# Decoder with linear attention, FFN, selective-scan, cross-attention and expert layers

A Trainium2 kernel in raw Bass, and a series of changes to it. Each change is traced through the code, then its result is given.

The kernel runs five engine streams inside one block, with hand-written semaphores as the only order between them; runtime `Fori` loops walk layers and pairs of sequences. In the selective-scan part `mixer(p, q)` computes the scan of pair `p` together with the cross attention of pair `q`, split into 32 units per pair. For each unit the scalar engine writes a decay into one of three `dA` tiles with `Exp`, turns it into int16 steps in one of two `steps16` tiles, and writes the stepped value back into `dA`. Vector scans it into one of three `uh` tiles, and the tensor engine sums the states in PSUM. `act_step`, `da_ready`, `scan_done`, `hc_ready` and `ysum_done` carry running counts that order each reuse.

## The inputs

The reference program's inputs, by name, type and shape:

~~~text
x: float32 [8, 256, 256]
ctx_768: float32 [8, 256, 192]
L0_attn_Wq: float32 [4, 256, 256]
L0_attn_bq: float32 [4, 256]
L0_attn_Wk: float32 [4, 256, 256]
L0_attn_bk: float32 [4, 256]
L0_attn_Wv: float32 [4, 256, 256]
L0_attn_bv: float32 [4, 256]
L0_attn_Wo: float32 [4, 256, 256]
L0_attn_bo: float32 [4, 256]
L0_attn_W1: float32 [4, 256, 1024]
L0_attn_b1: float32 [4, 1024]
L0_attn_W2: float32 [4, 1024, 256]
L0_attn_b2: float32 [4, 256]
L0_attn_g1: float32 [4, 256]
L0_attn_be1: float32 [4, 256]
L0_attn_g2: float32 [4, 256]
L0_attn_be2: float32 [4, 256]
L0_attn_gf: float32 [256]
L0_attn_bef: float32 [256]
L0_xattn_Wv: float32 [128, 256]
L0_xattn_bv: float32 [128]
L0_xattn_Wt: float32 [128, 192]
L0_xattn_bt: float32 [128]
L0_ffn_gate_w: float32 [256, 8]
L0_ffn_w0: float32 [256, 256]
L0_ffn_b0: float32 [256]
L0_ffn_w1: float32 [256, 256]
L0_ffn_b1: float32 [256]
L1_attn_in_proj_w: float32 [1024, 256]
L1_attn_in_proj_b: float32 [1024]
L1_attn_conv_w: float32 [512, 1, 4]
L1_attn_conv_b: float32 [512]
L1_attn_x_proj_w: float32 [96, 512]
L1_attn_dt_proj_w: float32 [512, 64]
L1_attn_dt_proj_b: float32 [512]
L1_attn_out_proj_w: float32 [256, 512]
L1_attn_out_proj_b: float32 [256]
L1_attn_A_log: float32 [512, 16]
L1_attn_D: float32 [512]
L1_xattn_Wq: float32 [256, 512]
L1_xattn_Wk: float32 [192, 512]
L1_xattn_Wv: float32 [192, 512]
L1_xattn_Wo: float32 [512, 256]
L1_xattn_bo: float32 [256]
L1_ffn_Wr: float32 [256, 8]
L1_ffn_br: float32 [8]
L1_ffn_W1: float32 [8, 256, 1024]
L1_ffn_b1: float32 [8, 1024]
L1_ffn_W2: float32 [8, 1024, 256]
L1_ffn_b2: float32 [8, 256]
~~~

## The kernel

This version passes the check below. Parts that the changes do not touch are left out, as marked.

~~~python
import numpy as np
import concourse.bass as bass
from concourse import mybir
from contextlib import ExitStack
F32 = mybir.dt.float32
BF16 = mybir.dt.bfloat16
I32 = mybir.dt.int32
I16 = mybir.dt.int16
ALU = mybir.AluOpType
ACT = mybir.ActivationFunctionType
AX = mybir.AxisListType.X
P = 128
B, S, D = 8, 256, 256
N = B * S
NT = N // P
KC = D // P
PAIRS = B // 2
TT = 4
W = TT * P
L, H, HD, FF = 4, 16, 16, 1024
FM = FF // P
VA = 32
HB = P // VA
LN_EPS, ATT_EPS = 1e-5, 1e-6
HX, CT, E0 = 128, 192, 8
DI, NS, DTR, KCONV = 512, 16, 64, 4
BC = 2 * NS
IC = DI // P
NG = 2
UNITS = NS // NG * IC
QH, QD = 8, 64
QI = QH * QD
QC = QI // P
NE, EF, CAP = 8, 1024, N * 2 // 8
SIM_EPS = 1e-8
NORM_MIN = 1e-30
DECAY_TOP = 1.0 - 2.0 ** -15
DECAY_STEPS = 2.0 ** 15
DECAY_MID = DECAY_STEPS - 0.5 - 2.0 ** -9
SCALE = QD ** -0.5
ATTN_STEPS, FFN_STEPS = 9, 12
END_STEPS = 5
SSM_STEPS, CROSS_STEPS = 55, 22
ACT_STEPS = 2 * UNITS
CROSS_SLOTS = 36
C_ID, C_TRI, C_STRICT, C_ONES, C_BD = 0, 128, 256, 384, 512
C_EVEN = C_BD + KC * P
C_ODD, C_MHALF, C_SLOT = C_EVEN + 1, C_EVEN + 2, C_EVEN + 6
C_MID = C_SLOT + 8
C_ALL = C_MID + 1
def shape_constants():
    c = np.zeros((P, C_ALL), np.float32)
    i = np.arange(P)
    c[:, C_ID:C_ID + P] = np.eye(P)
    c[:, C_TRI:C_TRI + P] = i[None, :] >= i[:, None]
    c[:, C_STRICT:C_STRICT + P] = i[None, :] > i[:, None]
    c[:, C_ONES:C_ONES + P] = 1.0
    c[:, C_BD:C_BD + KC * P] = (i // HD)[:, None] == (np.arange(KC * P) // VA)[None, :]
    c[:, C_EVEN] = (i // HD) % 2 == 0
    c[:, C_MID] = DECAY_MID
    c[:, C_ODD] = (i // HD) % 2 == 1
    c[:, C_MHALF:C_MHALF + 4] = -0.5
    c[:, C_SLOT:C_SLOT + 8] = 512.0 * np.arange(8)
    return c
class Steps:
    def __init__(self, eng, sem):
        self.eng, self.sem, self.base, self.n = eng, sem, 0, 0
    def loop(self, it, per):
        self.enter()
        self.per = per
        self.at(it * per)
    def enter(self):
        self.start = self.base + self.n
    def at(self, done):
        self.base, self.n = self.start + done, 0
    def end_loop(self, times):
        assert self.n == self.per, (self.n, self.per)
        self.base, self.n = self.start + times * self.per, 0
    def mark(self, ins):
        self.n += 1
        ins.then_inc(self.sem, 1)
        return self.base + self.n
    def passed(self, count):
        self.eng.wait_ge(self.sem, count)
    def after(self, ins):
        self.passed(self.mark(ins))
    def apart(self, ins):
        self.n += 1
        ins.then_inc(self.sem, 1)
        hold(self.eng, self.sem, self.base + self.n)
def hold(eng, sem, value):
    eng.wait_ge(sem, value)
    eng.sem_inc(HELD[0], 1)
HELD = [None]
def attention_and_ffn(eng, body):
    body(0, (0, 0), None)
    with eng.Fori(0, L - 1) as l:
        with eng.Fori(0, PAIRS - 1) as p:
            body(l * PAIRS + p + 1, (l, p + 1), (l, p))
        body(l * PAIRS + PAIRS, (l + 1, 0), (l, PAIRS - 1))
    with eng.Fori(0, PAIRS - 1) as p:
        body((L - 1) * PAIRS + p + 1, (L - 1, p + 1), (L - 1, p), p)
    body(L * PAIRS, None, (L - 1, PAIRS - 1), PAIRS - 1)
def ssm_and_cross(eng, body):
    body(0, None)
    with eng.Fori(0, PAIRS - 1) as q:
        body(q + 1, q)
    body(None, PAIRS - 1)
class Arena:
    def __init__(self, tile, at):
        self.tile, self.at, self.top = tile, at, at
    def __call__(self, *shape, rows=P):
        n = int(np.prod(shape))
        part = self.tile[0:rows, self.at:self.at + n]
        self.at += n
        if len(shape) == 2:
            part = part.rearrange("p (a b) -> p a b", a=shape[0])
        elif len(shape) == 3:
            part = part.rearrange("p (a b c) -> p a b c", a=shape[0], b=shape[1])
        return part
def decoder(nc, t, out):
    ctx = ExitStack()
    def sem(name):
        return ctx.enter_context(nc.semaphore(name))
    ts = bass.ts
    ARENA = 51 * 1024 + 576
    arena = ctx.enter_context(nc.sbuf_tensor("arena", [P, ARENA], F32))
# ... lines 128 to 137 left out
    PHASE = keep.at
# ... lines 139 to 157 left out
    EARLY = ARENA - (4 * HX + KC * E0 + KC * 2 * D + KC * 2 * DI + IC * (DTR + BC) + DI + IC * D + KC * NE
# ... lines 159 to 171 left out
    acol = a(IC, NS)
    assert a.at == ARENA and layers_top <= EARLY, (a.at, layers_top, EARLY)
    a = Arena(arena, PHASE)
    w_q, w_k, w_v, w_o = a(KC, QI), a(2, QI), a(2, QI), a(QC, D)
    xc, xn, xnT = a(TT, D), a(TT, D), a(KC, W)
    ctxT = a(2, W)
    STAGE = a.at
# ... lines 179 to 184 left out
    dtr, bc = a(W), a(W)
    steps16 = [one.bitcast(I16).rearrange("p (n t) -> p n t", n=NG) for one in (dtr, bc)]
    dtr, bc = dtr[0:DTR, :], bc[0:BC, :]
    late = a.at
    Bs, Cs = zip(*((a(NG, W), a(NG, W)) for _ in range(2)))
    units_at = a.at
    dA, uh = [a(NG, W) for _ in range(2)], [a(NG, W) for _ in range(2)]
    dA.append(a(NG, W))
    uh.append(xn.rearrange("p t d -> p (t d)").rearrange("p (n t) -> p n t", n=NG))
    def chunks_at(at):
        return arena[:, at:at + IC * W].rearrange("p (c t) -> p c t", c=IC)
    xpad = arena[:, units_at:units_at + IC * 2 * (S + KCONV - 1)].rearrange("p (c s t) -> p c s t", c=IC, s=2)
    soft_e, soft_l, soft_d, soft_r = chunks_at(units_at), chunks_at(units_at + IC * W), dtx, chunks_at(late + 2 * NG * W)
    xr, xrT = uh[0].rearrange("p n (t d) -> p (n t) d", d=D), dA[0]
    qT, kT, vv = a(QC, W), a(QC, W), a(TT, QI)
    mx, nm, sm = a(4, 2), a(4, 2), a(TT, QH)
# ... lines 201 to 216 left out
    rows_to = nc.dram_tensor("rows_to_experts", (NE * CAP, D), F32, kind="Internal").ap()
    bc_rows = nc.dram_tensor("bc_rows", (BC, W), F32, kind="Internal").ap()
    rows_back = nc.dram_tensor("rows_from_experts", (NE * CAP, D), F32, kind="Internal").ap()
    pa = [ctx.enter_context(nc.psum_tensor(f"pa{i}", [P, 512], F32)) for i in range(4)]
    pt = [ctx.enter_context(nc.psum_tensor(f"pt{i}", [P, 512], F32)) for i in range(2)]
    po = [ctx.enter_context(nc.psum_tensor(f"po{i}", [P, 512], F32)) for i in range(2)]
# ... lines 223 to 237 left out
    num_out, numT_done = sem("num_out"), sem("numT_done")
    wo_done, r1_ready, y_ready, yb_ready = sem("wo_done"), sem("r1_ready"), sem("y_ready"), sem("yb_ready")
    up_done, gelu_ready, down_done, down_out = sem("up_done"), sem("gelu_ready"), sem("down_done"), sem("down_out")
    zero_ready, zeroed = sem("zero_ready"), sem("zeroed")
    out_done = sem("out_done")
    w_cross_in = sem("w_cross_in")
    w_in_2, ctx_in, a_exp, a_ready = sem("w_in_2"), sem("ctx_in"), sem("a_exp"), sem("a_ready")
    xn_ready, xc_ready, x_kept, xf_kept = sem("xn_ready"), sem("xc_ready"), sem("x_kept"), sem("xf_kept")
    tr2_done, tr2_out = sem("tr2_done"), sem("tr2_out")
    vt_done, vt_ready, nrm_done, nrm_ready, dots_done = (sem(n) for n in ("vt_done", "vt_ready", "nrm_done", "nrm_ready", "dots_done"))
    gate_done, gl_ready, ge_ready, pair_done, eb_ready, sil_ready = (
        sem(n) for n in ("gate_done", "gl_ready", "ge_ready", "pair_done", "eb_ready", "sil_ready"))
    in_done, in_out, conv_ready, xs_ready, xp_done, xp_out = (
        sem(n) for n in ("in_done", "in_out", "conv_ready", "xs_ready", "xp_done", "xp_out"))
    dtp_done, soft_ready, dt_ready, bc_kept = (sem(n) for n in ("dtp_done", "soft_ready", "dt_ready", "bc_kept"))
    rows_in, starts_ready = [sem(f"rows_in{j}") for j in range(2)], sem("starts_ready")
    da_ready, scan_done, hc_ready, ysum_done, yg_ready, proj_done = (
        sem(n) for n in ("da_ready", "scan_done", "hc_ready", "ysum_done", "yg_ready", "proj_done"))
    qkv_done, qkv_out, s2_done, nm_ready, pexp_ready = (sem(n) for n in ("qkv_done", "qkv_out", "s2_done", "nm_ready", "pexp_ready"))
    pT_done, pT_out, av2_done, at2_ready, wo2_done = (sem(n) for n in ("pT_done", "pT_out", "av2_done", "at2_ready", "wo2_done"))
    route_done, wo2_out = sem("route_done"), sem("wo2_out")
    lost_ready, corrected = sem("lost_ready"), sem("corrected")
    u_ready, dtx_ready = sem("u_ready"), sem("dtx_ready")
    at2T_done, at2T_out = sem("at2T_done"), sem("at2T_out")
    xr_ready, xrT_done, xrT_out = sem("xr_ready"), sem("xrT_done"), sem("xrT_out")
    soft_e_ready, soft_u_ready, abs_ready, relu_ready = sem("soft_e_ready"), sem("soft_u_ready"), sem("abs_ready"), sem("relu_ready")
    logits_ready, sel_ready, rank_done, lt_ready, gexp_ready, places_ready = (
        sem(n) for n in ("logits_ready", "sel_ready", "rank_done", "lt_ready", "gexp_ready", "places_ready"))
    scattered, tr3_done, tr3_out, up3_done, gelu3_ready = (sem(n) for n in ("scattered", "tr3_done", "tr3_out", "up3_done", "gelu3_ready"))
    we_in, xg_in, down3_done, ye_ready, ye_kept = ([sem(f"{n}{j}") for j in range(2)] for n in ("we_in", "xg_in", "down3_done", "ye_ready", "ye_kept"))
    back_in, final_ready = [sem(f"back_in{p}") for p in range(PAIRS)], sem("final_ready")
    HELD[0] = sem("held")
    V_BV, V_BO, V_G1, V_BE1, V_B2, V_G2, V_BE2 = range(7)
    LAYERS_DONE = 2 * PAIRS * (L + 1)
    W2_IN, CROSS_W_IN = 16 * 13, 16 * 6
    GROUPS = PAIRS + 4 * L * PAIRS + PAIRS
    TR2, XN = 8, 4
    def row(i, n):
        return vecs[:, i, :].unsqueeze(1).broadcast_to([P, n, D])
    def two(tile, s):
        return tile[:, 2 * s:2 * s + 2, :]
    block = ctx.enter_context(nc.Block())
    @block.sync
    def _(sp):
        sp.dma_start(const, t["consts"]).then_inc(const_in, 16)
        for p in range(PAIRS):
            sp.dma_start(xst[:, TT * p:TT * p + TT, :],
                         t["x"][p * W:(p + 1) * W, :].rearrange("(t p) d -> p t d", p=P)).then_inc(x_in[p], 16)
        def layer_weights(l, first):
            def after(sem, per_pair):
                if not first:
                    sp.wait_ge(sem, l * PAIRS * per_pair)
            after(v_done, 2)
            for tile, name in ((wq, "L0_attn_Wq"), (wk, "L0_attn_Wk"), (wv, "L0_attn_Wv")):
                sp.dma_start(tile, t[name][l].rearrange("(k p) n -> p k n", p=P)).then_inc(qkv_w_in, 16)
            after(kf_ready, KC)
            sp.dma_start(qkb, t["qk_bias"][l]).then_inc(qkv_w_in, 16)
# ... lines 295 to 320 left out
        sp.dma_start(rows2, t["rows2"].partition_broadcast(P)).then_inc(w_in_2, 16)
        with sp.Fori(1, L) as l:
            layer_weights(l, False)
        sp.wait_ge(h_ready, LAYERS_DONE)
# ... lines 325 to 329 left out
        def context(p):
            sp.dma_start(ctxT[:, 0, :], t["ctxT"][0:P, ts(p, W)]).then_inc(ctx_in, 16)
            sp.dma_start(ctxT[0:CT - P, 1, :], t["ctxT"][P:CT, ts(p, W)]).then_inc(ctx_in, 16)
        def spread_rows(p, again):
            if again:
                for j in range(2):
                    sp.wait_ge(rows_in[j], 128 * p)
            sp.wait_ge(xp_out, 2 * p + 2)
            sp.dma_start(bc_rows, bc).then_inc(bc_kept, 16)
            sp.wait_ge(bc_kept, 16 * p + 16)
            for g in range(NS // NG):
                if g == 1:
                    sp.wait_ge(corrected, p + 1)
                    sp.wait_ge(dtx_ready, 2 * p + 1)
                if g >= 2:
                    sp.wait_ge(hc_ready, UNITS * p + IC * (g - 1))
                for first, tile in ((0, Bs[g % 2]), (NS, Cs[g % 2])):
                    sp.dma_start(tile, bc_rows[first + g * NG:first + g * NG + NG, :].partition_broadcast(P)).then_inc(rows_in[g % 2], 16)
        context(0)
        spread_rows(0, False)
        for p in range(1, PAIRS):
            sp.wait_ge(qkv_done, 12 * p - 4)
            context(p)
            spread_rows(p, True)
        sp.wait_ge(logits_ready, PAIRS)
        for first in (True, False):
            if first:
                loads = ExitStack()
                q = 0
            else:
                loads = sp.Fori(1, NE // 2)
            with loads as at:
                q = 0 if first else at
                for j in range(2):
                    if not first:
                        sp.wait_ge(ye_ready[j], 2 * q)
# ... lines 366 to 369 left out
                    sp.dma_start(b2e[j], t["L1_ffn_b2"][e].partition_broadcast(P)).then_inc(we_in[j], 16)
                    if first and j == 0:
                        sp.wait_ge(scattered, 16 * 2 * NT)
                    sp.dma_start(xg[j], rows_to[ts(e, CAP), :].rearrange("(t p) d -> p t d", p=P)).then_inc(xg_in[j], 16)
# ... lines 374 to 376 left out
        sp.wait_ge(out_done, 16 * PAIRS)
    @block.gpsimd
    def _(pool):
        step = Steps(pool, pool_step)
        def deviations(n, c, k):
            hold(pool, var_ready, n)
            step.apart(nc.gpsimd.tensor_scalar(ve[:, c:c + k], mv[:, c:c + k, 1], LN_EPS, None, ALU.add))
            nc.gpsimd.tensor_tensor(rstd[:, c:c + k], ve[:, c:c + k], mhalf[:, 0:k], ALU.pow).then_inc(rstd_ready, 1)
        nc.gpsimd.memset(zero, 0.0).then_inc(zero_ready, 1)
        hold(pool, const_in, 16)
        step.enter()
        deviations(1, 0, TT)
        pool.wait_ge(h_ready, 2)
        nc.gpsimd.tensor_copy(hbuf, hst[:, 0:TT, :]).then_inc(hbuf_ready, 1)
        with pool.Fori(1, PAIRS) as p:
            step.at(p)
            deviations(p + 1, 0, TT)
        step.at(PAIRS)
        step.enter()
        def layer(n, attn, ffn, end=None):
            m = n - 1
            if attn:
                la, p = attn
            if attn and ffn:
                hold(pool, h_ready, 2 * n + 2)
                hold(pool, tr_done, 6 * m + 2)
                nc.gpsimd.tensor_copy(hbuf, hst[:, ts(p, TT), :]).then_inc(hbuf_ready, 1)
            if ffn:
                groups = 4 * m if end is None else 4 * m + end
# ... lines 406 to 409 left out
            if attn:
                hold(pool, bvo_in, 16 * la + 16)
                if ffn:
                    hold(pool, r1_ready, 2 * m + 2)
                nc.gpsimd.tensor_tensor(xb, hst[:, ts(p, TT), :], row(V_BO, TT), ALU.add).then_inc(xb_ready, 1)
            if ffn:
                hold(pool, ln2_in, 16 * lf + 16)
                for s in range(2):
                    hold(pool, y_ready, 2 * m + s + 1)
                    nc.gpsimd.tensor_tensor(two(yb, s), two(y, s), row(V_B2, 2), ALU.add).then_inc(yb_ready, 1)
                for s in range(2):
                    deviations(PAIRS + groups + 2 + s + 1, 2 * s, 2)
                if end is not None:
                    deviations(PAIRS + groups + 5, 0, TT)
        attention_and_ffn(pool, layer)
        step.at(L * PAIRS * 4 + PAIRS)
        pool.sem_inc(x_kept, 1)
        pool.sem_inc(xf_kept, 1)
        step.enter()
        def mixer(p, q):
            groups = 0 if q is None else 5 * q + 4
            step.at(groups if q is None else groups + q + 1)
            if p is not None:
                for k in range(4):
                    if k == 3:
                        half = slice(IC // 2, IC)
                        hold(pool, lost_ready, p + 1)
                        step.apart(nc.gpsimd.tensor_tensor(soft_e[:, half], soft_e[:, half], soft_r[:, half], ALU.mult))
                        nc.gpsimd.tensor_tensor(dt[:, half], dt[:, half], soft_e[:, half], ALU.add).then_inc(corrected, 1)
                        hold(pool, dt_ready, 2 * p + 2)
                        for one in dA:
                            nc.gpsimd.memset(one.rearrange("p n (s t) -> p (n s) t", s=2)[:, :, 0], 0.0).then_inc(starts_ready, 1)
                    deviations(GROUPS + groups + k + 1, 0, TT)
                hold(pool, xc_ready, p + 1)
                nc.gpsimd.tensor_copy(xst[:, ts(p, TT), :], xc).then_inc(x_kept, 1)
            if q is not None:
                deviations(GROUPS + groups + (5 if p is not None else 1), 0, TT)
                hold(pool, xr_ready, q + 1)
                nc.gpsimd.tensor_copy(hst[:, ts(q, TT), :], xr).then_inc(xf_kept, 1)
        ssm_and_cross(pool, mixer)
        pool.wait_ge(zeroed, 16 * 4)
        pool.wait_ge(places_ready, 1)
        pool.wait_ge(xf_kept, PAIRS + 1)
        for i in range(NT):
            for k in range(2):
                nc.gpsimd.indirect_dma_start(
                    out=rows_to, out_offset=bass.IndirectOffsetOnAxis(ap=into[k][:, i:i + 1], axis=0), in_=hst[:, i, :], in_offset=None,
                    bounds_check=NE * CAP - 1, oob_is_err=False).then_inc(scattered, 16)
        with pool.Fori(0, NE // 2) as q:
            for j in range(2):
                hold(pool, ye_ready[j], 2 * q + 2)
                nc.gpsimd.dma_start(rows_back[ts(2 * q + j, CAP), :].rearrange("(t p) d -> p t d", p=P), ye[j]).then_inc(ye_kept[j], 16)
        for j in range(2):
            pool.wait_ge(ye_kept[j], 16 * (NE // 2))
        for i in range(NT):
            for k in range(2):
                nc.gpsimd.indirect_dma_start(
                    out=back[:, 2 * i + k, :], out_offset=None, in_=rows_back,
                    in_offset=bass.IndirectOffsetOnAxis(ap=outof[k][:, i:i + 1], axis=0),
                    bounds_check=NE * CAP - 1, oob_is_err=False).then_inc(back_in[i // TT], 16)
    @block.scalar
    def _(act):
        def layer(n, attn, ffn, end=None):
            m = n - 1
            def evacuate(k, dst, src):
                act.wait_ge(tr_done, 6 * n + k + 1)
                nc.scalar.copy(dst, src).then_inc(tr_out, 1)
# ... lines 477 to 487 left out
            for half in range(2):
                if ffn:
                    for i in range(FM // 2 * half, FM // 2 * (half + 1)):
                        act.wait_ge(up_done, FM * m + i + 1)
                        nc.scalar.activation(gT[:, i, :], pa[i % 4][:, :], ACT.Gelu, bias=b1[:, i:i + 1]).then_inc(gelu_ready, 1)
                if attn and half == 0:
                    for s in range(2):
                        evacuate(2 + s, ktok[:, s, :], pt[s][:, 0:D])
            def weighed(tile):
                act.wait_ge(av_done, 4 * n + tile + 1)
                nc.scalar.copy(num[tile % 2], po[tile % 2][:, :].rearrange("p (b q) -> p b q", b=H // HB)).then_inc(num_out, 1)
            def attention_evacuated(s):
                evacuate(4 + s, attT[:, :, s * S:(s + 1) * S], pt[s][:, :].rearrange("p (k t) -> p k t", k=KC))
# ... lines 501 to 510 left out
                attention_evacuated(1)
        attention_and_ffn(act, layer)
        a_ = nc.scalar.activation
        step = Steps(act, act_step)
        act.wait_ge(w_in_2, W2_IN)
        a_(acol, acol, ACT.Exp).then_inc(a_exp, 1)
        step.enter()
        def mixer(p, q):
            def input_transposed(k):
                for s in range(2):
                    act.wait_ge(tr2_done, TR2 * p + k + s + 1)
                    nc.scalar.copy(xnT[:, :, s * S:(s + 1) * S], pt[s][:, :].rearrange("p (k t) -> p k t", k=KC)).then_inc(tr2_out, 1)
            def gated(c):
                act.wait_ge(in_done, 8 * p + IC + c + 1)
                a_(zs[:, c, :], gate_banks[c][:, :], ACT.Silu, bias=in_b[:, IC + c:IC + c + 1]).then_inc(in_out, 1)
            def past_start(tile):
                return tile.rearrange("p n (s t) -> p (n s) t", s=2)[:, :, 1:]
            def decay_exp(i):
                g, c = i // IC, i % IC
                if i < IC:
                    act.wait_ge(dt_ready, 2 * p + 1 + i // 2)
                if i == 1:
                    act.wait_ge(corrected, p + 1)
                if i >= len(dA):
                    act.wait_ge(scan_done, UNITS * p + i - len(dA) + 1)
                for n in range(NG):
                    last = a_(past_start(dA[i % len(dA)])[:, 2 * n:2 * n + 2, :], dt[:, c, :].rearrange("p (s t) -> p s t", s=2)[:, :, 1:],
                              ACT.Exp, scale=acol[:, c, NG * g + n:NG * g + n + 1])
                return step.mark(last)
            def decay_steps(i, exped):
                step.passed(exped)
                if i == 1:
                    act.wait_ge(bc_kept, 16 * p + 16)
                if i >= 2:
                    act.wait_ge(da_ready, UNITS * p + i - 1)
                return step.mark(a_(past_start(steps16[i % 2]), past_start(dA[i % len(dA)]), ACT.Relu, scale=-DECAY_STEPS, bias=const[:, C_MID:C_MID + 1]))
            def decay_value(i, stepped):
                step.passed(stepped)
                a_(past_start(dA[i % len(dA)]), past_start(steps16[i % 2]), ACT.Copy, scale=-1.0 / DECAY_STEPS, bias=DECAY_TOP).then_inc(da_ready, 1)
            def projected(first, end):
                for r in range(first, end):
                    act.wait_ge(qkv_done, 12 * p + r + 1)
                    bank = (pt[r % 2], pa[2 + r % 2], pa[r % 4])[r // 4]
                    nc.scalar.copy((kT, vv, qT)[r // 4][:, r % 4, :], bank[:, :]).then_inc(qkv_out, 1)
            def cross(i):
                if i % 2 == 0 and 1 <= i // 2 <= 16:
                    u = i // 2 - 1
                    tile, h0 = u // 4, 4 * (u % 4 // 2) + u % 2
                    act.wait_ge(nm_ready, 16 * q + u + 1)
                    if u >= 2:
                        act.wait_ge(pT_done, 16 * q + u - 1)
                    for b in range(2):
                        last = a_(pexp[u % 2][:, b, :], bank_score[:, b * S:(b + 1) * S], ACT.Exp, bias=nm[:, u % 4, b:b + 1], scale=SCALE,
                                  accum_out=sm[:, tile, h0 + 2 * b:h0 + 2 * b + 1])
                    last.then_inc(pexp_ready, 1)
                if i % 2 == 1 and 0 <= (i - 3) // 2 < 16:
                    u = (i - 3) // 2
                    act.wait_ge(pT_done, 16 * q + u + 1)
                    if u >= 2:
                        act.wait_ge(av2_done, 16 * q + u - 1)
                    nc.scalar.copy(pT[u % 2], bank_tr[:, :].rearrange("p (b i) -> p b i", b=4)).then_inc(pT_out, 1)
                if i % 8 == 3 and i >= 11:
                    act.wait_ge(at2T_done, 4 * q + (i - 11) // 8 + 1)
                    nc.scalar.copy(at2T, bank_tr[:, :].rearrange("p (k t) -> p k t", k=QC)).then_inc(at2T_out, 1)
            if p is not None:
                step.at(ACT_STEPS * p)
                for k, (i, full, square, norm, of) in enumerate(((1, tT, tsq, tn, pa[3][:, :]), (0, vT, vsq, vn, pa[2][:, 0:TT]))):
                    if k:
                        input_transposed(0)
                    act.wait_ge(vt_done, 2 * p + k + 1)
                    a_(full, pa[i][:, :], ACT.Identity, bias=sim_b[:, i:i + 1]).then_inc(vt_ready, 1)
                    a_(square, pa[i][:, :], ACT.Square, bias=sim_b[:, i:i + 1]).then_inc(vt_ready, 1)
                    act.wait_ge(nrm_done, 2 * p + k + 1)
                    a_(norm, of, ACT.Sqrt).then_inc(nrm_ready, 1)
                input_transposed(2)
                act.wait_ge(gl_ready, p + 1)
                a_(lg, lg, ACT.Exp).then_inc(ge_ready, 1)
                for i in range(TT):
                    act.wait_ge(eb_ready, TT * p + i + 1)
                    a_(eb[:, i, :], eb[:, i, :], ACT.Silu).then_inc(sil_ready, 1)
                input_transposed(4)
                if q is not None:
                    act.wait_ge(xf_kept, q + 1)
                for c in range(IC):
                    act.wait_ge(in_done, 8 * p + c + 1)
                    a_(xpad[:, c, :, 3:3 + S], pa[c][:, :].rearrange("p (s t) -> p s t", s=2), ACT.Identity,
                       bias=in_b[:, c:c + 1]).then_inc(in_out, 1)
                for c in range(IC):
                    act.wait_ge(conv_ready, IC * p + c + 1)
                    a_(xs[:, c, :], xs[:, c, :], ACT.Silu).then_inc(xs_ready, 1)
                    if c < IC - 1:
                        gated(c)
                act.wait_ge(xp_done, 2 * p + 1)
                nc.scalar.copy(dtr, pa[0][0:DTR, :]).then_inc(xp_out, 1)
                act.wait_ge(xp_done, 2 * p + 2)
                nc.scalar.copy(bc, pt[1][0:BC, :]).then_inc(xp_out, 1)
                gated(IC - 1)
                for c in range(IC):
                    act.wait_ge(dtp_done, IC * p + c + 1)
                    a_(soft_e[:, c, :], pa[c][:, :], ACT.Abs, bias=dt_b[:, c:c + 1]).then_inc(abs_ready, 1)
                act.wait_ge(abs_ready, IC * p + IC)
                halves = [slice(0, IC // 2), slice(IC // 2, IC)]
                for half in halves:
                    a_(soft_e[:, half], soft_e[:, half], ACT.Exp, scale=-1.0).then_inc(soft_e_ready, 1)
                for k, half in enumerate(halves):
                    act.wait_ge(soft_u_ready, 2 * p + k + 1)
                    a_(soft_l[:, half], soft_d[:, half], ACT.Ln).then_inc(soft_ready, 1)
                stepped = decay_steps(0, decay_exp(0))
            for i in range(CROSS_SLOTS):
                if p is not None and i == UNITS + 2:
                    projected(0, 4)
                if p is not None and i < UNITS:
                    if i + 1 < UNITS:
                        exped = decay_exp(i + 1)
                    decay_value(i, stepped)
                    if i + 1 < UNITS:
                        stepped = decay_steps(i + 1, exped)
                if q is not None:
                    cross(i)
            if p is not None:
                projected(4, 8)
                input_transposed(6)
                projected(8, 12)
            if q is not None:
                for s in range(2):
                    act.wait_ge(xrT_done, 2 * q + s + 1)
                    nc.scalar.copy(xrT[:, :, s * S:(s + 1) * S], pt[s][:, :].rearrange("p (k t) -> p k t", k=KC)).then_inc(xrT_out, 1)
        ssm_and_cross(act, mixer)
        act.wait_ge(lt_ready, 1)
        a_(gexp, gexp, ACT.Exp).then_inc(gexp_ready, 1)
        with act.Fori(0, NE // 2) as q:
            for j in range(2):
                for s in range(2):
                    act.wait_ge(tr3_done, 4 * q + 2 * j + s + 1)
                    nc.scalar.copy(xgT[:, :, s * S:(s + 1) * S], pt[s][:, :].rearrange("p (k t) -> p k t", k=KC)).then_inc(tr3_out, 1)
                act.wait_ge(we_in[j], 64 * q + 64)
                for m in range(EF // P):
                    act.wait_ge(up3_done, 16 * q + 8 * j + m + 1)
                    a_(gTe[:, m, :], pa[m % 4][:, :], ACT.Gelu, bias=b1e[j][:, m:m + 1]).then_inc(gelu3_ready, 1)
    @block.vector
    def _(dve):
        step = Steps(dve, dve_step)
        v = nc.vector
        def normalise(n, c, src, dst):
            for i, one in enumerate(src):
                last = v.bn_stats(out=stats[:, c + i, :], in_=one)
            step.apart(last)
            for i in range(len(src)):
                last = v.bn_aggr(out=mv[:, c + i, :], in_=stats[:, c + i, :])
            last.then_inc(var_ready, 1)
            dve.wait_ge(rstd_ready, n)
            for i, one in enumerate(src):
                last = v.tensor_scalar(dst[i], one, mv[:, c + i, 0:1], rstd[:, c + i:c + i + 1], ALU.subtract, ALU.mult)
            return last
        step.after(v.memset(vaug, 0.0))
        step.after(v.memset(vaug[:, :, :, HD], 1.0))
        dve.wait_ge(const_in, 16)
        step.enter()
        def first_rows(p):
            step.at(p)
            at = [bass.ds(p * TT + i, 1) for i in range(TT)]
            normalise(p + 1, 0, [xst[:, j, :].rearrange("p a d -> p (a d)") for j in at],
                      [hst[:, j, :].rearrange("p a d -> p (a d)") for j in at]).then_inc(h_ready, 2)
        dve.wait_ge(x_in[0], 16)
        first_rows(0)
        for p in range(1, PAIRS):
            dve.wait_ge(x_in[p], 16)
        with dve.Fori(1, PAIRS) as p:
            first_rows(p)
        step.at(PAIRS)
        step.enter()
        def layer(n, attn, ffn, end=None):
# ... lines 683 to 685 left out
            def statistics(s, rows):
                for i in (2 * s, 2 * s + 1):
                    last = v.bn_stats(out=stats[:, i, :], in_=rows[:, i, :])
                step.apart(last)
                for i in (2 * s, 2 * s + 1):
                    last = v.bn_aggr(out=mv[:, i, :], in_=stats[:, i, :])
                last.then_inc(var_ready, 1)
            def scaled(group, s, rows, dst, gamma):
                dve.wait_ge(rstd_ready, PAIRS + 4 * m + ended + group + 1)
                for i in (2 * s, 2 * s + 1):
                    last = v.tensor_scalar(dst[:, i, :], rows[:, i, :], mv[:, i, 0:1], rstd[:, i:i + 1], ALU.subtract, ALU.mult)
                step.after(last)
                step.after(v.tensor_tensor(two(dst, s), two(dst, s), row(gamma, 2), ALU.mult))
# ... lines 699 to 713 left out
            if attn:
# ... lines 715 to 725 left out
                dve.wait_ge(kf_ready, KC * n + KC)
                v.tensor_scalar(kE, kf, const[:, C_EVEN:C_EVEN + 1], None, ALU.mult).then_inc(keo_ready, 1)
                v.tensor_scalar(kO, kf, const[:, C_ODD:C_ODD + 1], None, ALU.mult).then_inc(keo_ready, 1)
                dve.wait_ge(bvo_in, 16 * la + 16)
                for s in range(2):
# ... lines 731 to 740 left out
            def mask_scores(tile):
                if tile >= 2:
                    dve.wait_ge(av_done, 4 * n + tile - 1)
                for g in range(4):
                    i = 4 * tile + g
                    dve.wait_ge(sc_done, 16 * n + i + 1)
                    v.tensor_tensor(scm[:, i % 8, :, :], pa[g][:, :].rearrange("p (h q) -> p h q", h=4),
                                    tri.unsqueeze(1).broadcast_to([P, 4, P]), ALU.mult).then_inc(scm_ready, 1)
            def divide(tile):
                dve.wait_ge(numT_done, 4 * n + tile + 1)
                num = pt[tile % 2][:, :].rearrange("p (h e) -> p h e", h=H)
                step.after(v.tensor_scalar(den[:, tile, :], num[:, :, HD], ATT_EPS, None, ALU.add))
                step.after(v.reciprocal(den[:, tile, :], den[:, tile, :]))
                v.tensor_tensor(att[:, tile, :].rearrange("p (h e) -> p h e", h=H), num[:, :, 0:HD],
                                den[:, tile, :].unsqueeze(2).broadcast_to([P, H, HD]), ALU.mult).then_inc(att_ready, 1)
            def ffn_residual(s):
                dve.wait_ge(down_done, 2 * m + s + 1)
                dve.wait_ge(yb_ready, 2 * m + s + 1)
                v.tensor_tensor(two(r1, s), po[s][:, :].rearrange("p (t d) -> p t d", t=2), two(yb, s), ALU.add).then_inc(down_out, 1)
                dve.wait_ge(down_out, 2 * m + s + 1)
                statistics(s, r1)
            def ffn_normalised(s):
                scaled(2 + s, s, r1, r1, V_G2)
                v.tensor_tensor(hst[:, bass.ds(pf * TT + 2 * s, 2), :], two(r1, s), row(V_BE2, 2), ALU.add).then_inc(h_ready, 1)
# ... lines 765 to 803 left out
        def mixer(p, q):
            step.at((SSM_STEPS * p if p is not None else SSM_STEPS * PAIRS) + (CROSS_STEPS * q if q is not None else 0))
            xct, xnt = [xc[:, i, :] for i in range(TT)], [xn[:, i, :] for i in range(TT)]
            def wide(r, n):
                return r.unsqueeze(1).broadcast_to([P, n, r.shape[1]])
            groups = GROUPS + (0 if q is None else 5 * q + 4)
            def normalised(k):
                normalise(groups + k, 0, xct, xnt).then_inc(xn_ready, 1)
            def cross(i):
                if i % 2 == 0 and i // 2 < 16:
                    u = i // 2
                    dve.wait_ge(s2_done, 16 * q + u + 1)
                    step.after(v.tensor_reduce(mx[:, u % 4, :], bank_score[:, :].rearrange("p (b j) -> p b j", b=2), AX, ALU.max))
                    v.tensor_scalar(nm[:, u % 4, :], mx[:, u % 4, :], -SCALE, None, ALU.mult).then_inc(nm_ready, 1)
                if i % 8 == 0 and i >= 8:
                    tile = i // 8 - 1
                    dve.wait_ge(av2_done, 16 * q + 4 * tile + 4)
                    step.after(v.reciprocal(sm[:, tile, :], sm[:, tile, :]))
                    v.tensor_tensor(at2.rearrange("p (h d) -> p h d", h=QH), bank_av[:, :].rearrange("p (h d) -> p h d", h=QH),
                                    sm[:, tile, :].unsqueeze(2).broadcast_to([P, QH, QD]), ALU.mult).then_inc(at2_ready, 1)
                if i % 8 == 3 and i >= 11:
                    tile = (i - 11) // 8
                    row_of = xst[:, bass.ds(q * TT + tile, 1), :].rearrange("p a d -> p (a d)")
                    dve.wait_ge(wo2_done, 4 * q + tile + 1)
                    if tile == 0:
                        dve.wait_ge(x_kept, q + 2)
                    v.tensor_tensor(row_of, bank_score[:, 0:D], row_of, ALU.add).then_inc(wo2_out, 1)
            def drive(i):
                g, c = i // IC, i % IC
                if c == 0:
                    dve.wait_ge(rows_in[g % 2], 32 * (4 * p + g // 2 + 1))
                if i >= len(uh):
                    dve.wait_ge(ysum_done, UNITS * p + i - len(uh) + 1)
                v.tensor_tensor(uh[i % len(uh)], dtx[:, c, :].unsqueeze(1).broadcast_to([P, NG, W]), Bs[g % 2], ALU.mult).then_inc(u_ready, 1)
            def unit(i):
                g, c = i // IC, i % IC
                decay, h = dA[i % len(dA)], uh[i % len(uh)]
                flat = "p n t -> p (n t)"
                dve.wait_ge(da_ready, UNITS * p + i + 1)
                dve.wait_ge(u_ready, UNITS * p + i + 1)
                v.tensor_tensor_scan(h.rearrange(flat), decay.rearrange(flat), h.rearrange(flat), 0.0, ALU.mult, ALU.add).then_inc(scan_done, 1)
                if q is not None and i:
                    cross(i - 1)
                if i + 1 < UNITS:
                    drive(i + 1)
                dve.wait_ge(scan_done, UNITS * p + i + 1)
                v.tensor_tensor(h, h, Cs[g % 2], ALU.mult).then_inc(hc_ready, 1)
            if p is not None:
# ... lines 852 to 937 left out
            if p is not None:
                dve.wait_ge(dtx_ready, 2 * p + 2)
                dve.wait_ge(starts_ready, len(dA) * (p + 1))
                drive(0)
            for i in range(UNITS):
# ... lines 943 to 948 left out
            if p is not None:
                for c in range(IC):
                    dve.wait_ge(ysum_done, UNITS * p + UNITS - IC + c + 1)
                    step.after(v.scalar_tensor_tensor(dtx[:, c, :], xs[:, c, :], skip[:, c:c + 1], pa[c][:, :], ALU.mult, ALU.add))
                    v.tensor_tensor(dtx[:, c, :], dtx[:, c, :], zs[:, c, :], ALU.mult).then_inc(yg_ready, 1)
# ... lines 954 to 974 left out
        def each(row):
            return row.unsqueeze(2).broadcast_to([P, NT, NE])
# ... lines 977 to 1030 left out
    def _(pe):
        mm = nc.tensor.matmul
        def transposed(dst, src):
            return nc.tensor.transpose(dst, src, ident)
# ... lines 1035 to 1065 left out
            def weighed_transposed(tile):
                pe.wait_ge(num_out, 4 * n + tile + 1)
                if tile == 2:
                    pe.wait_ge(tr_out, 6 * n + 5)
                for b in range(H // HB):
                    last = transposed(pt[tile % 2][:, ts(b, P)], num[tile % 2][:, b, :])
                last.then_inc(numT_done, 1)
            def attention_transposed(s):
                pe.wait_ge(att_ready, 4 * n + 2 * s + 2)
                for k in range(KC):
                    for i in range(2):
                        last = transposed(pt[s][:, ts(2 * k + i, P)], att[:, 2 * s + i, ts(k, P)])
                last.then_inc(tr_done, 1)
            def project(s):
                pe.wait_ge(tr_out, 6 * n + 4 + s + 1)
                pe.wait_ge(scm_ready, 16 * n + 13 + s)
                for i in range(2):
                    for k in range(KC):
                        last = mm(pa[s][:, ts(i, D)], attT[:, k, ts(2 * s + i, P)], wo[:, k, :], start=k == 0, stop=k == KC - 1)
                last.then_inc(wo_done, 1)
# ... lines 1086 to 1184 left out
        def mixer(p, q):
            def input_transposed(k, n):
                pe.wait_ge(xn_ready, XN * p + n)
                for s in range(2):
                    if k:
                        pe.wait_ge(tr2_out, TR2 * p + k + s - 1)
                    for c in range(KC):
                        for i in range(2):
                            last = transposed(pt[s][:, ts(2 * c + i, P)], xn[:, 2 * s + i, ts(c, P)])
                    last.then_inc(tr2_done, 1)
                pe.wait_ge(tr2_out, TR2 * p + k + 2)
            def state_sum(i):
                g, c = i // IC, i % IC
                pe.wait_ge(hc_ready, UNITS * p + i + 1)
                for n in range(NG):
                    last = mm(pa[c][:, :], ident, uh[i % len(uh)][:, n, :], start=g == 0 and n == 0, stop=g == NS // NG - 1 and n == NG - 1)
                last.then_inc(ysum_done, 1)
# ... lines 1202 to 1249 left out
            def cross_scores(i):
                if i % 2 == 0 and i // 2 < 16:
                    scores2(i // 2)
            def cross(i):
                if i % 2 == 1 and i // 2 < 16:
                    weights_transposed(i // 2)
                if i % 2 == 0 and 1 <= i // 2 <= 16:
                    weigh2(i // 2 - 1)
                if i % 8 == 2 and i >= 10:
                    tile = i // 8 - 1
                    pe.wait_ge(at2_ready, 4 * q + tile + 1)
                    pe.wait_ge(pT_out, 16 * q + min(4 * tile + 5, 16))
                    for c in range(QC):
                        last = transposed(bank_tr[:, ts(c, P)], at2[:, ts(c, P)])
                    last.then_inc(at2T_done, 1)
                if i % 8 == 3 and i >= 11:
                    tile = i // 8 - 1
                    pe.wait_ge(at2T_out, 4 * q + tile + 1)
                    pe.wait_ge(pexp_ready, 16 * q + min(4 * tile + 6, 16))
                    for c in range(QC):
                        last = mm(bank_score[:, 0:D], at2T[:, c, :], w_o[:, c, :], start=c == 0, stop=c == QC - 1)
                    last.then_inc(wo2_done, 1)
# ... lines 1272 to 1440 left out
def kernel(**inputs):
# ... lines 1442 to 1445 left out
    aps = {k: nc.dram_tensor("in_" + k, a.shape, F32, kind="ExternalInput").ap() for k, a in arrays.items()}
    out = nc.dram_tensor("out", (N, D), F32, kind="ExternalOutput").ap()
# ... lines 1448 to 1451 left out
~~~

## The check

Each version is built for the chip and then run in the instruction-level simulator with its race detector on. The run must end, and the outputs must be finite and agree with the reference within bounds. A version can fail by a data race (a PSUM bank conflict among them), a semaphore race, a deadlock, NaN or inf, wrong values, a read of memory that it has not written, or a refusal by the build. The simulator fills memory that was never written with NaN and refuses most reads of bytes that still belong to an earlier tile.

## Change 1, to the kernel above

~~~diff
--- before.py
+++ after.py
@@ -41,7 +41,7 @@
 ATTN_STEPS, FFN_STEPS = 9, 12
 END_STEPS = 5
 SSM_STEPS, CROSS_STEPS = 55, 22
-ACT_STEPS = 2 * UNITS
+ACT_STEPS = UNITS
 CROSS_SLOTS = 36
 C_ID, C_TRI, C_STRICT, C_ONES, C_BD = 0, 128, 256, 384, 512
 C_EVEN = C_BD + KC * P
~~~

The change halves `ACT_STEPS` from `2 * UNITS` to `UNITS`, so the scalar engine's `step.at(ACT_STEPS * p)` starts each pair after the first at a different base count. Two things are to be checked: whether `ACT_STEPS` equals the number of `step.mark` calls that one pair makes on `act_step`, and whether each `step.passed` before a read of `dA` or `steps16` waits for that tile's own write in every pair.

`decay_exp` ends with `return step.mark(last)` and `decay_steps` ends with `return step.mark(...)`. Each runs once for every one of the `UNITS` = 8 × 4 = 32 units: unit 0 before the slot loop, units 1 to 31 inside it. One pair therefore raises `act_step` by 64, while `step.at(ACT_STEPS * p)` now advances the base by only 32.

In pair 0 the base is 0 and each `step.passed` waits for its own write. When that pair ends, `act_step` stands at 64. In pair 1 the base is 32, so `decay_exp(0)` returns 33, and `step.passed(exped)` in `decay_steps` waits for a count that pair 0 has already exceeded.

The Relu of unit 0 then reads `dA[0]` directly behind the two `Exp` activations that write it. For unit 0 no other wait stands between them. The Trainium skill's ScalarE page states that back-to-back ACTIVATEs overlap, so queue order does not complete the write before the read. The read of `dA[0]` in pair 1 races with the `Exp`.

Verdict: it fails with a data race.

Result: the version failed with a data race.

~~~text
RaceCondition: Single-core race (core 0)
READ(arena) without proper synchronization with prior op WRITE(arena) which is Activation instruction #606, but this READ is only synchronized with Activation instructions through #604.
Prior Instruction I-1980 : ACT Activation wait:S[dt_ready]>=R[Activation_tmp_1869] out=[dt.float32@arena_set+30648:[[52800, 128], [256, 2], [1, 255]]] in=[dt.float32@arena_set+21432:[[52800, 128], [256, 2], [1, 255]], 0, dt.float32@arena_set+52736:[[52800, 128], [1, 1]], 0] func=ActivationFunctionType.Exp 
[cut]
~~~

## Change 2, to the kernel above

~~~diff
--- before.py
+++ after.py
@@ -41,7 +41,7 @@
 ATTN_STEPS, FFN_STEPS = 9, 12
 END_STEPS = 5
 SSM_STEPS, CROSS_STEPS = 55, 22
-ACT_STEPS = 2 * UNITS
+ACT_STEPS = UNITS
 CROSS_SLOTS = 36
 C_ID, C_TRI, C_STRICT, C_ONES, C_BD = 0, 128, 256, 384, 512
 C_EVEN = C_BD + KC * P
@@ -250,7 +250,7 @@
     in_done, in_out, conv_ready, xs_ready, xp_done, xp_out = (
         sem(n) for n in ("in_done", "in_out", "conv_ready", "xs_ready", "xp_done", "xp_out"))
     dtp_done, soft_ready, dt_ready, bc_kept = (sem(n) for n in ("dtp_done", "soft_ready", "dt_ready", "bc_kept"))
-    rows_in, starts_ready = [sem(f"rows_in{j}") for j in range(2)], sem("starts_ready")
+    rows_in, starts_ready, steps_ready = [sem(f"rows_in{j}") for j in range(2)], sem("starts_ready"), sem("steps_ready")
     da_ready, scan_done, hc_ready, ysum_done, yg_ready, proj_done = (
         sem(n) for n in ("da_ready", "scan_done", "hc_ready", "ysum_done", "yg_ready", "proj_done"))
     qkv_done, qkv_out, s2_done, nm_ready, pexp_ready = (sem(n) for n in ("qkv_done", "qkv_out", "s2_done", "nm_ready", "pexp_ready"))
@@ -276,6 +276,8 @@
         return vecs[:, i, :].unsqueeze(1).broadcast_to([P, n, D])
     def two(tile, s):
         return tile[:, 2 * s:2 * s + 2, :]
+    def past_start(tile):
+        return tile.rearrange("p n (s t) -> p (n s) t", s=2)[:, :, 1:]
     block = ctx.enter_context(nc.Block())
     @block.sync
     def _(sp):
@@ -439,6 +441,10 @@
                         hold(pool, dt_ready, 2 * p + 2)
                         for one in dA:
                             nc.gpsimd.memset(one.rearrange("p n (s t) -> p (n s) t", s=2)[:, :, 0], 0.0).then_inc(starts_ready, 1)
+                        for i in range(UNITS):
+                            hold(pool, steps_ready, UNITS * p + i + 1)
+                            nc.gpsimd.tensor_scalar(past_start(dA[i % len(dA)]), past_start(steps16[i % 2]), -1.0 / DECAY_STEPS, DECAY_TOP,
+                                                    ALU.mult, ALU.add).then_inc(da_ready, 1)
                     deviations(GROUPS + groups + k + 1, 0, TT)
                 hold(pool, xc_ready, p + 1)
                 nc.gpsimd.tensor_copy(xst[:, ts(p, TT), :], xc).then_inc(x_kept, 1)
@@ -523,8 +529,6 @@
             def gated(c):
                 act.wait_ge(in_done, 8 * p + IC + c + 1)
                 a_(zs[:, c, :], gate_banks[c][:, :], ACT.Silu, bias=in_b[:, IC + c:IC + c + 1]).then_inc(in_out, 1)
-            def past_start(tile):
-                return tile.rearrange("p n (s t) -> p (n s) t", s=2)[:, :, 1:]
             def decay_exp(i):
                 g, c = i // IC, i % IC
                 if i < IC:
@@ -543,10 +547,8 @@
                     act.wait_ge(bc_kept, 16 * p + 16)
                 if i >= 2:
                     act.wait_ge(da_ready, UNITS * p + i - 1)
-                return step.mark(a_(past_start(steps16[i % 2]), past_start(dA[i % len(dA)]), ACT.Relu, scale=-DECAY_STEPS, bias=const[:, C_MID:C_MID + 1]))
-            def decay_value(i, stepped):
-                step.passed(stepped)
-                a_(past_start(dA[i % len(dA)]), past_start(steps16[i % 2]), ACT.Copy, scale=-1.0 / DECAY_STEPS, bias=DECAY_TOP).then_inc(da_ready, 1)
+                a_(past_start(steps16[i % 2]), past_start(dA[i % len(dA)]), ACT.Relu, scale=-DECAY_STEPS, bias=const[:, C_MID:C_MID + 1])\
+                    .then_inc(steps_ready, 1)
             def projected(first, end):
                 for r in range(first, end):
                     act.wait_ge(qkv_done, 12 * p + r + 1)
@@ -619,14 +621,12 @@
             for i in range(CROSS_SLOTS):
                 if p is not None and i == UNITS + 2:
                     projected(0, 4)
-                if p is not None and i < UNITS:
-                    if i + 1 < UNITS:
-                        exped = decay_exp(i + 1)
-                    decay_value(i, stepped)
-                    if i + 1 < UNITS:
-                        stepped = decay_steps(i + 1, exped)
+                if p is not None and i + 1 < UNITS:
+                    exped = decay_exp(i + 1)
                 if q is not None:
                     cross(i)
+                if p is not None and i + 1 < UNITS:
+                    decay_steps(i + 1, exped)
             if p is not None:
                 projected(4, 8)
                 input_transposed(6)
~~~

The change replaces `decay_value` with a Pool `tensor_scalar`, has `decay_steps` signal `steps_ready`, moves it after `cross(i)`, and sets `ACT_STEPS` to `UNITS`. Two things are to be checked: whether every reuse of `dA` and `steps16` across the engines is ordered by `steps_ready`, `da_ready` and `scan_done`, and whether Pool's `UNITS` loop and the reordered slots leave no circular wait.

Pool's unit i rewrites `dA[i % 3]` from `steps16[i % 2]` after `steps_ready` ≥ 32p + i + 1, raised by Relu i; there are 32 Relus per pair. Relu i ≥ 2 waits for `da_ready` ≥ 32p + i − 1, so Pool's unit i − 2 has finished with that `steps16`. `Exp` i ≥ 3 waits for scan i − 3, which itself awaited `da_ready`. Across pairs, Vector's unit 31 awaits `da_ready` = 32(p + 1) before the next pair's `xn_ready`, on which the scalar engine's `input_transposed(0)` depends through `tr2_done`. Only `decay_exp` marks `act_step`: 32, equal to `ACT_STEPS`.

Relus 0 to i are issued before `cross(i)`, so Pool delivers decays 0 to i without it, the set that `decay_value(i)` used to complete there. `decay_exp(i + 1)` needs scan i − 2 and `decay_steps(i + 1)` needs Pool's unit i − 1; both rest on earlier Relus.

Pool's loop delays its `x_kept` and `xf_kept`, but Vector awaits `x_kept` = q + 2 and the scalar engine `xf_kept` = q + 1, both complete after the previous mixer. `deviations` at `k` = 3 stands behind the loop too, but Vector normalises that group into `xn`, which is `uh[2]` during the scan, and its rows go through `input_transposed(6)`, which the scalar engine takes after its slots, so that group follows the scan. No circle closes.

Verdict: it passes the check.

Result: the version passed the check.

## Change 3, to the kernel above

~~~diff
--- before.py
+++ after.py
@@ -347,7 +347,7 @@
                     sp.dma_start(tile, bc_rows[first + g * NG:first + g * NG + NG, :].partition_broadcast(P)).then_inc(rows_in[g % 2], 16)
         context(0)
         spread_rows(0, False)
-        for p in range(1, PAIRS):
+        with sp.Fori(1, PAIRS) as p:
             sp.wait_ge(qkv_done, 12 * p - 4)
             context(p)
             spread_rows(p, True)
~~~

The change turns the sync engine's unrolled Python loop over pairs 1 to `PAIRS - 1` into a runtime `sp.Fori` loop. Two things are to be checked: whether the waits on `qkv_done`, `rows_in`, `bc_kept` and `hc_ready` take the same values with a runtime `p`, and whether `context(p)` loads the same columns into `ctxT` when `ts(p, W)` is a runtime slice.

Both forms call `context(p)` and `spread_rows(p, True)` for p = 1, 2, 3 in that order. Every awaited count is linear in `p`: `qkv_done` 12p − 4 gives 8, 20, 32; `rows_in[j]` 128p; `bc_kept` 16p + 16; `hc_ready` 32p + 4(g − 1). The increments match: per pair each `rows_in[j]` gets four groups × two tiles × 16 = 128, and `bc_kept` gets 16. `again` and `g` stay Python values, so `if g == 1` and `Bs[g % 2]` are settled while building. Sync already waits on runtime counts, in `layer_weights(l, False)` under `with sp.Fori(1, L) as l`.

`ts(p, W)` selects columns 512p to 512p + 511 on the DRAM side only; `ctxT[:, 0, :]` and `ctxT[0:CT - P, 1, :]` do not depend on `p`. Pool slices DRAM in the same way with `rows_back[ts(2 * q + j, CAP), :]` under a runtime `q`.

The overwrite of `ctxT` waits for 12(p − 1) + 8, which by `(kT, vv, qT)[r // 4]` covers all eight key and value projections of the preceding pair. The same loads run behind the same waits.

Verdict: it passes the check.

Result: the version passed the check.
